# A change to a kernel

A Trainium2 kernel in raw Bass. Each change is traced through the code before it is run; then its result is given, and at the end why.

## The inputs

From the reference program:

~~~python
kernel_name = 'mk_seq_postln_d1_jaxref_r8_615207'
_drawn_inputs = setup_inputs
def setup_inputs(seed: int=0):
    np.random.seed(seed)
    _w = jnp.asarray
    def _L0_attn_setup():
        import jax, jax.numpy as jnp
        import numpy as np
        from jax import lax
        D_MODEL = 128
        N_HEADS = 8
        D_HEAD = 64
        D_INNER = N_HEADS * D_HEAD
        B, T = (4, 512)
        LN_EPS = 1e-05
        NORM_EPS = 1e-12
        key = jax.random.key(seed)
        ks = jax.random.split(key, 6)
        s_proj = (2.0 / (D_MODEL + D_INNER)) ** 0.5
        x = jax.random.normal(ks[0], (B, T, D_MODEL), jnp.float32)
        Wq = jax.random.normal(ks[1], (D_MODEL, D_INNER), jnp.float32) * s_proj
        Wk = jax.random.normal(ks[2], (D_MODEL, D_INNER), jnp.float32) * s_proj
        Wv = jax.random.normal(ks[3], (D_MODEL, D_INNER), jnp.float32) * s_proj
        Wa = jax.random.normal(ks[4], (D_MODEL, D_INNER), jnp.float32) * s_proj
        ba = jnp.full((D_INNER,), 3.0, jnp.float32)
        Wo = jax.random.normal(ks[5], (D_INNER, D_MODEL), jnp.float32) * s_proj
        gamma = jnp.ones((D_MODEL,), jnp.float32)
        beta = jnp.zeros((D_MODEL,), jnp.float32)
        return {'x': x, 'Wq': Wq, 'Wk': Wk, 'Wv': Wv, 'Wa': Wa, 'ba': ba, 'Wo': Wo, 'gamma': gamma, 'beta': beta}
    _L0_attn_in = _L0_attn_setup()
    def _L0_ffn_setup():
        import jax, jax.numpy as jnp
        import numpy as np
        H = 128
        F = 512
        E = 8
        K = 2
        B, S = (2, 128)
        key = jax.random.key(seed)
        k0, k1, k2, k3, k4 = jax.random.split(key, 5)
        s = 0.02
        x = jax.random.normal(k0, (B, S, H), dtype=jnp.float32)
        Wr = jax.random.normal(k1, (E, H), dtype=jnp.float32) * s
        W1 = jax.random.normal(k2, (E, H, F), dtype=jnp.float32) * s
        W3 = jax.random.normal(k3, (E, H, F), dtype=jnp.float32) * s
        W2 = jax.random.normal(k4, (E, F, H), dtype=jnp.float32) * s
        return {'x': x, 'Wr': Wr, 'W1': W1, 'W2': W2, 'W3': W3}
    _L0_ffn_in = _L0_ffn_setup()
    _d = {'L0_attn_x': _L0_attn_in['x'], 'L0_attn_Wq': _L0_attn_in['Wq'], 'L0_attn_Wk': _L0_attn_in['Wk'], 'L0_attn_Wv': _L0_attn_in['Wv'], 'L0_attn_Wa': _L0_attn_in['Wa'], 'L0_attn_ba': _L0_attn_in['ba'], 'L0_attn_Wo': _L0_attn_in['Wo'], 'L0_attn_gamma': _L0_attn_in['gamma'], 'L0_attn_beta': _L0_attn_in['beta'], 'L0_ffn_Wr': _L0_ffn_in['Wr'], 'L0_ffn_W1': _L0_ffn_in['W1'], 'L0_ffn_W2': _L0_ffn_in['W2'], 'L0_ffn_W3': _L0_ffn_in['W3']}
    _x0 = _d['L0_attn_x']
    _d['L0_attn_x'] = jax.random.normal(jax.random.fold_in(jax.random.key(seed), 1), (16, 256, 128), dtype=_x0.dtype)
    del _x0
    return _d
def setup_inputs(seed=0):
    import zlib
    import numpy as np
    out = dict(_drawn_inputs(seed))
    spreads = {'L0_attn_ba': (3.0, 0.2), 'L0_attn_gamma': (1.0, 0.2), 'L0_attn_beta': (0.0, 0.1)}
    factors = {'L0_ffn_Wr': 7.781, 'L0_ffn_W1': 6.858, 'L0_ffn_W2': 6.834, 'L0_ffn_W3': 6.823}
    for name, (base, spread) in spreads.items():
        noise = np.random.default_rng([zlib.crc32(name.encode()), seed]).standard_normal(out[name].shape)
        drawn = base * np.exp(spread * noise) if base else spread * noise
        out[name] = jnp.asarray(drawn.astype(out[name].dtype))
    for name, factor in factors.items():
        out[name] = (out[name] * factor).astype(out[name].dtype)
    return out
~~~

## The kernel

This version passes the check below. Parts that the changes do not touch are left out, as marked.

~~~python
import math
from contextlib import ExitStack
import concourse.bass as bass
import concourse.mybir as mybir
P = 128
F32 = mybir.dt.float32
I32 = mybir.dt.int32
F32R = mybir.dt.float32r
ALU = mybir.AluOpType
ACT = mybir.ActivationFunctionType
AXIS = mybir.AxisListType
LN_EPS = 1e-5
# ... lines 13 to 17 left out
def at_least(eng, sem, count):
    if isinstance(count, int) and count <= 0:
        return
    eng.wait_ge(sem, count)
def build(nc, x, wq, wk, wv, wa, ba_t, wo, gamma, beta, wr_t, w1, w2, w3, out):
    B, T, D = x.shape
    DI = wq.shape[1]
# ... lines 25 to 30 left out
    NT = B * T
    TPB = T // P
    NTILES = NT // P
    BLK = 512
    TB = BLK // P
    NBLK = NT // BLK
# ... lines 37 to 50 left out
    with ExitStack() as ctx:
# ... lines 52 to 70 left out
        earlier = sb("earlier", [P, P])
# ... lines 72 to 94 left out
        wq_parts, wk_parts, wv_parts, wa_parts = ((sb_att(n + "_hi", [P, DI], F32R), sb_att(n + "_lo", [P, DI], F32R))
# ... lines 96 to 101 left out
        s_wa, s_wq, s_wk, s_wv, s_wo, s_wr = (sem(n + "_loaded") for n in ("wa", "wq", "wk", "wv", "wo", "wr"))
# ... lines 103 to 108 left out
        s_fill, s_pads, s_turn = sem("empty_rows_filled"), sem("empty_tiles_sent"), sem("pool_turn")
        s_sent = sem("rows_sent")
        m_first, m_pad, m_table = sem("m_first"), sem("m_pad"), sem("m_table")
        s_bn = sem("ln0_stats")
        s_ag = sem("ln0_aggregated")
        s_rs = sem("ln0_rstd")
        s_xh = sem("ln0_normalised")
        s_xt = sem("ln0_transposed")
        s_xn_whole = sem("xn_written")
        s_xn = sem("xn_split")
        s_w_high = sem("attention_weights_high")
        s_ws = sem("attention_weights_split")
        z_ready, q_ready, k_ready = sem("z_ready"), sem("q_ready"), sem("k_ready")
        v_ready, ss_ready = sem("v_ready"), sem("ss_ready")
        at_ready, av_done, o_ready, y_ready = sem("at_ready"), sem("av_done"), sem("o_ready"), sem("y_ready")
        z_done = sem("z_done")
        e_done, sp_done, sq_done = sem("e_done"), sem("sp_done"), sem("sq_done")
        eq_done, ek_done, o_copied = sem("eq_done"), sem("ek_done"), sem("o_copied")
        l_done, qd_done, kd_done = sem("l_done"), sem("qd_done"), sem("kd_done")
        masked, rn_done, vs_done = sem("masked"), sem("rn_done"), sem("vs_done")
        ss_done = sem("ss_done")
        y_done, rng_done = sem("y_done"), sem("rng_done")
        xs_done, lc_raw, lc_done = sem("xs_done"), sem("lc_raw"), sem("lc_done")
        s_fl = sem("flag_steps")
        s_flag_sum = sem("flag_sum")
        s_flag = sem("flag_ready")
        def load_table(number):
            nc.scalar.add_instruction(mybir.InstLoadActFuncSet(
                act_func_set_id=number, name=nc.get_next_instruction_name(),
                engine=mybir.EngineType.Activation, ins=[], outs=[]))
        def product(out, x_parts, w_parts):
            for k, (a, b) in enumerate(((0, 0), (0, 1), (1, 0))):
                mm = nc.tensor.matmul(out, x_parts[a], w_parts[b], start=k == 0, stop=k == 2)
            return mm
        def join_halves(dve, st, mean, var, tmp, done, base):
            nc.vector.tensor_tensor(mean[:], st[:, :, 1], st[:, :, 4], ALU.add).then_inc(done, 1)
            nc.vector.tensor_tensor(tmp[:], st[:, :, 1], st[:, :, 4], ALU.subtract).then_inc(done, 1)
            nc.vector.tensor_tensor(var[:], st[:, :, 2], st[:, :, 5], ALU.add).then_inc(done, 1)
            dve.wait_ge(done, base + 3)
            nc.vector.tensor_scalar(mean[:], mean[:], 0.5, None, ALU.mult).then_inc(done, 1)
            nc.vector.scalar_tensor_tensor(tmp[:], tmp[:], 0.25, tmp[:], ALU.mult, ALU.mult).then_inc(done, 1)
            dve.wait_ge(done, base + 5)
            nc.vector.scalar_tensor_tensor(var[:], var[:], 1.0 / D, tmp[:], ALU.mult, ALU.add).then_inc(done, 1)
        with nc.Block() as block, ExitStack() as c1:
            def sb1(name, shape, dt=F32):
                return c1.enter_context(nc.sbuf_tensor(name, shape, dt))
            def ps1(name, shape):
                return c1.enter_context(nc.psum_tensor(name, shape, F32))
            xs = sb1("xs_hi", [P, 2, T], F32R), sb1("xs_lo", [P, 2, T], F32R)
            sp = sb1("sp", [P, G, T])
            lsum = sb1("lsum", [P, G, T])
            lc = sb1("lc", [P, G, T])
            eq = lsum
            ek = lc
            k2 = sp
            qd = sb1("qd", [P, 2, G, T])
            kd = sb1("kd", [P, 2, G, T])
            vs = sb1("vs", [P, 2, TPB, DI])
            ss = sb1("ss", [P, TPB, H])
            rn = sb1("rn", [P, TPB, H])
            am = sb1("am", [P, 4, 3 * P])
            ob = sb1("ob", [P, G, T])
            NX = 4
            XT, BPX = NTILES // NX, NBLK // NX
            st0 = sb1("st0", [P, NTILES, 6])
            mean0, var0, rs0, tmp0 = (sb1(n, [P, NTILES]) for n in ("mean0", "var0", "rs0", "tmp0"))
            pA = ps1("pA", [P, G, T])
            pB = ps1("pB", [P, G * T])
            pAT = [ps1(f"pAT{i}", [P, 512]) for i in range(2)]
            pO = [ps1(f"pO{i}", [P, HG, T]) for i in range(2)]
            turned = [pO[a][:].rearrange("p h t -> p (h t)") for a in range(BPX)]
            pV = pB[:, :].rearrange("p (n c) -> p n c", n=TPB)
            pQ = pB[:, :].rearrange("p (g t) -> p g t", g=G)
            pSS = pAT[1][:, 0:TPB * H].rearrange("p (n h) -> p n h", n=TPB)
            pY = pAT[0][:, 0:TPB * D].rearrange("p (n d) -> p n d", n=TPB)
            def rows(loop_engine, step):
                step(0, 0)
                step(1, 1)
                with loop_engine.Fori(1, B // 2 - 1) as j:
                    step(2 * j, 0)
# ... lines 189 to 194 stand in the diff
                return (qd, kd)[blk // 2 % 2][:, 1].rearrange("p g t -> p (g t)")[:, blk % 2 * BLK:(blk % 2 + 1) * BLK]
            def of_part(n):
                return slice(n * XT, (n + 1) * XT)
            def is_last(i):
                return isinstance(i, int) and i == B - 1
            @block.sync
            def _(sync):
                for n in range(NX):
                    sync.dma_start(x_sb[:, of_part(n), :], x_d[:, of_part(n), :]).then_inc(s_x[n], 16)
                sync.dma_start(raw[3], wv).then_inc(s_wv, 16)
                sync.dma_start(wo_sb[:], wo.rearrange("(g p) d -> p g d", p=P)).then_inc(s_wo, 16)
                sync.dma_start(wr_sb[:], wr_t).then_inc(s_wr, 16)
                sync.dma_start(w1_lo[:].bitcast(F32), w1.rearrange("e h f -> h e f")).then_inc(s_wm, 16)
                sync.dma_start(w2_sb[:], w2.rearrange("e (c p) h -> p e c h", p=P)).then_inc(s_wm, 16)
            @block.tensor
            def _(pe):
                def turn_x(n):
                    for a in range(BPX):
                        blk = n * BPX + a
                        pe.wait_ge(s_xh, TB * (blk + 1))
                        at_least(pe, s_xn_whole, 2 * (blk - BPX + 1))
                        for t in range(TB):
                            mm = nc.tensor.transpose(turned[a][:, t * P:(t + 1) * P], y_sb[:, blk * TB + t, :], ident[:])
                        mm.then_inc(s_xt, 1)
                def project(dst, w, b):
                    for g in range(G):
                        mm = product(dst[:, g, :], [part[:, g * P:(g + 1) * P] for part in w],
                                     [part[:, bass.ds(b * T, T)] for part in xn])
                    return mm
                def gates(b):
                    at_least(pe, kd_done, b)
                    project(pA, wa_parts, b).then_inc(z_ready, 1)
                def queries(b):
                    at_least(pe, vs_done, b)
                    project(pQ, wq_parts, b).then_inc(q_ready, 1)
                def keys(b):
                    pe.wait_ge(z_done, G * (b + 1))
                    project(pA, wk_parts, b).then_inc(k_ready, 1)
                def v_norms(b, p):
                    pe.wait_ge(qd_done, b + 1)
                    pe.wait_ge(xs_done, 2 * (b + 1))
                    for n in range(TPB):
                        mm = product(pV[:, n, :], [part[:, p, n * P:(n + 1) * P] for part in xs],
                                     [part[:] for part in wv_parts])
                    mm.then_inc(v_ready, 1)
                    pe.wait_ge(sq_done, b + 1)
                    at_least(pe, masked, H * b)
                    for n in range(TPB):
                        for g in range(G):
                            mm = nc.tensor.matmul(pSS[:, n, :], k2[:, g, n * P:(n + 1) * P], head_sel[:, g, :],
                                                  start=g == 0, stop=g == G - 1)
                    mm.then_inc(ss_ready, 1)
                def scores(b, p, h):
                    if h == 0:
                        pe.wait_ge(kd_done, b + 1)
                        pe.wait_ge(qd_done, b + 1)
                        at_least(pe, y_done, b)
                    elif h == 1:
                        pe.wait_ge(ss_done, b + 1)
                    else:
                        pe.wait_ge(masked, H * b + h - 1)
                    g, r = h // HG, slice(DH * (h % HG), DH * (h % HG) + DH)
                    at = pAT[h % 2]
                    nc.tensor.matmul(at[:, 0:T], kd[r, p, g, 0:P], qd[r, p, g, :], start=True, stop=True)
                    nc.tensor.matmul(at[:, T:T + P], kd[r, p, g, P:T], qd[r, p, g, P:T],
                                     start=True, stop=True).then_inc(at_ready, 1)
                def values(b, p, h):
                    if h == 0:
                        pe.wait_ge(vs_done, b + 1)
                        at_least(pe, o_copied, 2 * b - 1)
                    if h == H // 2:
                        at_least(pe, o_copied, 2 * b)
                    pe.wait_ge(masked, H * b + h + 1)
                    g, r = h // HG, slice(DH * (h % HG), DH * (h % HG) + DH)
                    o = pO[g // 2][r, g % 2, :]
                    nc.tensor.matmul(o, vs[:, p, 0, h * DH:(h + 1) * DH], am[:, h % 4, 0:T],
                                     start=True, stop=False, skip_group_check=True)
                    mm = nc.tensor.matmul(o[:, P:T], vs[:, p, 1, h * DH:(h + 1) * DH], am[:, h % 4, T:T + P],
                                          start=False, stop=True, skip_group_check=True)
                    mm.then_inc(av_done, 1)
                def project_out(b):
                    pe.wait_ge(o_copied, 2 * b + 2)
                    pe.wait_ge(masked, H * b + H - 1)
                    for n in range(TPB):
                        for g in range(G):
                            mm = nc.tensor.matmul(pY[:, n, :], ob[:, g, n * P:(n + 1) * P], wo_sb[:, g, :],
                                                  start=g == 0, stop=g == G - 1)
                    mm.then_inc(y_ready, 1)
# ... lines 283 to 289 stand in the diff
                queries(0)
                pe.wait_ge(s_ws, 3)
                keys(0)
                turn_x(2)
                pe.wait_ge(s_const, CONSTS)
# ... lines 295 to 303 stand in the diff
                    scores(i, p, 1)
                    if not is_last(i):
                        queries(i + 1)
                    for h in range(H):
                        values(i, p, h)
                        if h + 2 < H:
                            scores(i, p, h + 2)
                        if h == 0 and not is_last(i):
                            keys(i + 1)
                    if not is_last(i):
                        v_norms(i + 1, 1 - p)
                    project_out(i)
                rows(pe, step)
            @block.scalar
            def _(act):
                act.dma_start(raw[0], wa).then_inc(s_wa, 16)
                act.dma_start(gamma_sb[:], gamma.rearrange("(p a) -> p a", a=1)).then_inc(s_affine, 16)
                act.dma_start(beta_sb[:], beta.rearrange("(p a) -> p a", a=1)).then_inc(s_affine, 16)
                act.dma_start(ba_sb[:], ba_t).then_inc(s_affine, 16)
                act.dma_start(raw[1], wq).then_inc(s_wq, 16)
                act.dma_start(raw[2], wk).then_inc(s_wk, 16)
                act.dma_start(w3_lo[:].bitcast(F32), w3.rearrange("e h f -> h e f")).then_inc(s_wm, 16)
                load_table(EXP_LN_SET)
                def deviations(n):
                    tl = of_part(n)
                    act.wait_ge(s_ag, 6 * (n + 1))
                    nc.scalar.activation(rs0[:, tl], var0[:, tl], ACT.Ln, bias=eps_sb[:, 0:1]).then_inc(s_rs, 1)
                    act.wait_ge(s_rs, 2 * n + 1)
                    nc.scalar.activation(rs0[:, tl], rs0[:, tl], ACT.Exp, scale=-0.5).then_inc(s_rs, 1)
                def write_xn(n):
                    for a in range(BPX):
                        blk = n * BPX + a
                        act.wait_ge(s_xt, blk + 1)
                        at_least(act, s_xn, blk - 3)
# ... lines 338 to 343 stand in the diff
                    act.wait_ge(e_done, b + 1)
                    nc.scalar.activation(sp[:], sp[:], ACT.Ln, bias=1.0).then_inc(sp_done, 1)
                def squares(b):
                    act.wait_ge(k_ready, b + 1)
                    act.wait_ge(l_done, b + 1)
                    nc.scalar.activation(k2[:], pA[:], ACT.Square).then_inc(sq_done, 1)
                def decays(b):
                    act.wait_ge(lc_done, b + 1)
                    nc.scalar.activation(eq[:], lc[:], ACT.Exp, scale=-1.0).then_inc(eq_done, 1)
                    act.wait_ge(rng_done, b + 1)
                    act.wait_ge(eq_done, b + 1)
                    nc.scalar.activation(ek[:], lc[:], ACT.Exp).then_inc(ek_done, 1)
                def norms(b):
                    act.wait_ge(ss_done, b + 1)
                    at_least(act, vs_done, b)
                    nc.scalar.activation(rn[:], ss[:], ACT.Ln, scale=SS_SCALE).then_inc(rn_done, 1)
                    act.wait_ge(rn_done, 2 * b + 1)
                    nc.scalar.activation(rn[:], rn[:], ACT.Exp, scale=-0.5, bias=log_scale[:, 0:1]).then_inc(rn_done, 1)
                def copy_out(b, j):
                    act.wait_ge(av_done, H * b + 4 * (j + 1))
                    if j == 0:
                        at_least(act, y_ready, b)
# ... lines 366 to 384 stand in the diff
                        squares(i + 1)
                        decays(i + 1)
                    copy_out(i, 0)
                    copy_out(i, 1)
                    if not is_last(i):
                        norms(i + 1)
                rows(act, step)
            @block.gpsimd
            def _(pool):
                nc.gpsimd.memset(ident[:], 0.0).then_inc(s_id0, 1)
                nc.gpsimd.memset(eps_sb[:], LN_EPS).then_inc(s_id0, 1)
                pool.wait_ge(s_id0, 2)
                nc.gpsimd.affine_select(out=ident[:], in_=ident[:], compare_op=ALU.not_equal, fill=1.0,
                                        base=0, pattern=[[-1, P]], channel_multiplier=1).then_inc(s_id, 1)
                nc.gpsimd.memset(causal[:], 1.0).then_inc(s_const0, 1)
                nc.gpsimd.memset(head_sel[:], 1.0).then_inc(s_const0, 1)
                nc.gpsimd.memset(ones_col[:], 1.0).then_inc(s_const0, 1)
                nc.gpsimd.memset(keep[:], 1.0).then_inc(s_const0, 1)
                nc.gpsimd.memset(log_scale[:], 0.5 * math.log(SS_SCALE)).then_inc(s_const0, 1)
                nc.gpsimd.iota(iota_i[:], pattern=[[1, E]], base=-E, channel_multiplier=0).then_inc(s_iota, 1)
                nc.gpsimd.memset(earlier[:], 1.0).then_inc(s_const0, 1)
                nc.gpsimd.memset(all_ones[:], 1.0).then_inc(s_const0, 1)
                nc.gpsimd.memset(ones8[:], 1.0).then_inc(s_const0, 1)
                nc.gpsimd.memset(empty[:], 0.0).then_inc(s_const0, 1)
                nc.gpsimd.iota(made_i[:], pattern=[[P, TOPK * NTILES + 1]], base=0, channel_multiplier=1).then_inc(s_iota, 1)
                nc.gpsimd.iota(table_i[:], pattern=[[1, NSLOT]], base=0, channel_multiplier=0).then_inc(s_iota, 1)
                nc.gpsimd.iota(lane_i[:], pattern=[[0, 1]], base=0, channel_multiplier=1).then_inc(s_iota, 1)
                pool.wait_ge(s_const0, 9)
                for c in (0, 2):
                    tri = causal[:, c * P:(c + 1) * P]
                    nc.gpsimd.affine_select(out=tri, in_=tri, compare_op=ALU.is_ge, fill=0.0,
                                            base=0, pattern=[[1, P]], channel_multiplier=-1).then_inc(s_const, 1)
                nc.gpsimd.affine_select(out=head_sel[:], in_=head_sel[:], compare_op=ALU.is_ge, fill=0.0,
                                        base=0, pattern=[[P, G], [-DH, H]],
                                        channel_multiplier=1).then_inc(s_const, 1)
                pool.wait_ge(s_const, 3)
                nc.gpsimd.affine_select(out=head_sel[:], in_=head_sel[:], compare_op=ALU.is_ge, fill=0.0,
                                        base=DH - 1, pattern=[[-P, G], [DH, H]],
                                        channel_multiplier=-1).then_inc(s_const, 1)
                nc.gpsimd.memset(keep[:, :, 0:1], 0.0).then_inc(s_const, 1)
                nc.gpsimd.affine_select(out=earlier[:], in_=earlier[:], compare_op=ALU.is_ge, fill=0.0,
                                        base=-1, pattern=[[1, P]], channel_multiplier=-1).then_inc(s_const, 1)
                pool.wait_ge(s_iota, 4)
                nc.gpsimd.tensor_copy(iota8[:], iota_i[:]).then_inc(s_const, 1)
                nc.gpsimd.tensor_copy(tile_no[:], table_i[:]).then_inc(s_const, 1)
                nc.gpsimd.tensor_copy(lane_f[:], lane_i[:]).then_inc(s_const, 1)
                nc.gpsimd.tensor_copy(empty[:, D + 1:D + 2], made_i[:, TOPK * NTILES:TOPK * NTILES + 1]).then_inc(s_const, 1)
                nc.gpsimd.tensor_copy(made_to[:].rearrange("p k n -> p (k n)"), made_i[:, 0:TOPK * NTILES]).then_inc(s_const, 1)
                pool.wait_ge(s_const, 11)
                nc.gpsimd.tensor_scalar(expert_no[:], iota8[:], float(E), None, ALU.add).then_inc(s_const, 1)
                nc.gpsimd.tensor_scalar(tile_edge[:], tile_no[:], float(P), None, ALU.mult).then_inc(s_const, 1)
                pool.wait_ge(s_const, 13)
# ... lines 437 to 447 stand in the diff
                        pool.wait_ge(s_xn_whole, 2 * (blk + 1))
                        nc.gpsimd.tensor_tensor(xn[1][:, c], whole(blk), xn[0][:, c].bitcast(F32),
                                                ALU.subtract).then_inc(s_xn, 1)
                def prepare(b, p):
# ... lines 452 to 469 stand in the diff
            @block.vector
            def _(dve):
                flat = "p g t -> p (g t)"
                def statistics(n):
                    tl = of_part(n)
                    dve.wait_ge(s_x[n], 16)
                    for t in range(n * XT, (n + 1) * XT):
                        nc.vector.bn_stats(st0[:, t, :], x_sb[:, t, :]).then_inc(s_bn, 1)
                    dve.wait_ge(s_bn, XT * (n + 1))
                    join_halves(dve, st0[:, tl], mean0[:, tl], var0[:, tl], tmp0[:, tl], s_ag, 6 * n)
                def normalise(n):
                    dve.wait_ge(s_rs, 2 * (n + 1))
# ... lines 482 to 487 stand in the diff
                    for g in range(G):
                        nc.vector.tensor_scalar(sp[:, g, :], pA[:, g, :], ba_sb[:, g:g + 1], GATE_FLOOR,
                                                ALU.add, ALU.max).then_inc(z_done, 1)
                def scan(b, p):
                    dve.wait_ge(sp_done, b + 1)
                    at_least(dve, qd_done, b)
                    nc.vector.tensor_tensor_scan(lsum[:].rearrange(flat), keep[:].rearrange(flat),
                                                 sp[:].rearrange(flat), 0.0, ALU.mult, ALU.add).then_inc(l_done, 1)
                def centre(b, p):
                    dve.wait_ge(l_done, b + 1)
                    at_least(dve, kd_done, b)
                    for g in range(G):
                        nc.vector.tensor_scalar(lc[:, g, :], lsum[:, g, :], lsum[:, g, P - 1:P], DECAY_LIMIT,
                                                ALU.subtract, ALU.min).then_inc(lc_raw, 1)
                    dve.wait_ge(lc_raw, G * (b + 1))
                    nc.vector.tensor_scalar(lc[:], lc[:], -DECAY_LIMIT, None, ALU.max).then_inc(lc_done, 1)
                def decay_q(b, p):
                    dve.wait_ge(q_ready, b + 1)
                    dve.wait_ge(eq_done, b + 1)
                    at_least(dve, at_ready, H * (b - 1))
                    nc.vector.tensor_tensor(qd[:, p], pQ, eq[:], ALU.mult).then_inc(qd_done, 1)
                def decay_k(b, p):
                    dve.wait_ge(sq_done, b + 1)
                    dve.wait_ge(ek_done, b + 1)
                    nc.vector.tensor_tensor(kd[:, p], pA[:], ek[:], ALU.mult).then_inc(kd_done, 1)
                def note_range(b, p):
                    dve.wait_ge(lc_done, b + 1)
                    nc.vector.tensor_copy(rng_sb[:, bass.ds(b, 1), :, :].rearrange("p a g e -> p (a g) e"),
                                          lc[:, :, 0:T:T - 1]).then_inc(rng_done, 1)
                def scale_v(b, p):
                    dve.wait_ge(ss_ready, b + 1)
                    at_least(dve, rn_done, 2 * b)
                    nc.vector.tensor_scalar(ss[:], pSS, NORM_EPS ** 2, None, ALU.max).then_inc(ss_done, 1)
                    dve.wait_ge(rn_done, 2 * b + 2)
                    dve.wait_ge(v_ready, b + 1)
                    at_least(dve, av_done, H * (b - 1))
                    nc.vector.tensor_tensor(vs[:, p].rearrange("p n (h d) -> p (n h) d", h=H),
                                            pB[:, :].rearrange("p (m d) -> p m d", d=DH),
                                            rn[:].rearrange("p n h -> p (n h)").unsqueeze(2).to_broadcast([P, TPB * H, DH]),
                                            ALU.mult).then_inc(vs_done, 1)
                def mask(b, h):
                    dve.wait_ge(at_ready, H * b + h + 1)
                    at_least(dve, av_done, H * b + h - 3)
                    nc.vector.tensor_tensor(am[:, h % 4, :], pAT[h % 2][:, 0:3 * P], causal[:],
                                            ALU.mult).then_inc(masked, 1)
                def residual(b):
                    dve.wait_ge(y_ready, b + 1)
                    nc.vector.scalar_tensor_tensor(y_sb[:, bass.ds(TPB * b, TPB), :], x_sb[:, bass.ds(TPB * b, TPB), :],
                                                   2.0, pY, ALU.mult, ALU.add).then_inc(y_done, 1)
                def step(i, p):
                    between = {-1: [gate_logits], 1: [scan], 2: [centre, note_range],
                               4: [decay_q], 5: [decay_k], 7: [scale_v]}
                    for h in range(-1, H):
                        if h >= 0:
                            mask(i, h)
                        if not is_last(i):
                            for stage_of_next in between.get(h, []):
                                stage_of_next(i + 1, 1 - p)
                    residual(i)
# ... lines 547 to 556 stand in the diff
                centre(0, 0)
                note_range(0, 0)
                normalise(2)
                decay_q(0, 0)
                decay_k(0, 0)
                normalise(3)
                scale_v(0, 0)
                rows(dve, step)
                dve.wait_ge(rng_done, B)
                nc.vector.tensor_tensor(rng_sb[:], rng_sb[:], rng_sb[:], ALU.mult).then_inc(s_fl, 1)
                dve.wait_ge(s_fl, 1)
                nc.vector.tensor_scalar(rng_sb[:], rng_sb[:], DECAY_LIMIT ** 2, None, ALU.is_lt).then_inc(s_fl, 1)
                dve.wait_ge(s_fl, 2)
                nc.vector.tensor_reduce(flag_f[:, 0:1], rng_sb[:].rearrange("p b g e -> p (b g e)"), AXIS.X,
                                        ALU.min).then_inc(s_fl, 1)
        with nc.Block() as block, ExitStack() as c2:
            pF = c2.enter_context(nc.psum_tensor("pF", [P, 512], F32))
            @block.tensor
            def _(pe):
                pe.wait_ge(s_fl, 3)
                nc.tensor.matmul(pF[0:1, 0:1], flag_f[:, 0:1], ones_col[:], start=True, stop=True).then_inc(s_flag_sum, 1)
            @block.vector
            def _(dve):
                dve.wait_ge(s_flag_sum, 1)
                nc.vector.tensor_copy(flag_i[0:1, :], pF[0:1, 0:1]).then_inc(s_flag, 1)
        with nc.Block() as block, ExitStack() as c3:
            def sb3(name, shape):
                return c3.enter_context(nc.sbuf_tensor(name, shape, F32))
            g_a = sb3("g_a", [P, T])
            g_k2 = sb3("g_k2", [P, T])
            g_q = sb3("g_q", [P, T])
            g_v = sb3("g_v", [P, T])
            g_n = sb3("g_n", [P, T])
            g_k = sb3("g_k", [P, T])
            g_kv, g_s, g_qs = sb3("g_kv", [P, T]), sb3("g_s", [P, T]), sb3("g_qs", [P, T])
            g_o = sb3("g_o", [P, G, T])
            same_head = sb3("same_head", [P, P])
            spread = sb3("spread", [P, HG, DH])
            place = sb3("place", [P, P])
            window = sb3("window", [P, 3 * DH])
            pz, pk, pq, pv, pn, pb, po, py = (c3.enter_context(nc.psum_tensor(f"g_p{n}", [P, 512], F32))
                                              for n in "zkqvnboy")
            g_const, g_proj, g_act, g_ss = sem("g_const"), sem("g_proj"), sem("g_act"), sem("g_ss")
            g_clamped, g_norm, g_in = sem("g_clamped"), sem("g_norm"), sem("g_in")
            g_sel, g_row, g_kv_done, g_s_done = sem("g_sel"), sem("g_row"), sem("g_kv_done"), sem("g_s_done")
            g_qs_done, g_summed, g_out = sem("g_qs_done"), sem("g_summed"), sem("g_out")
            g_y, g_y_done, g_z = sem("g_y"), sem("g_y_done"), sem("g_z")
            def out_of_range(eng):
                eng.wait_ge(s_flag, 1)
                return eng.If(eng.value_load(flag_i[0:1, 0:1]) < P)
            @block.gpsimd
            def _(pool):
                with out_of_range(pool):
                    nc.gpsimd.memset(same_head[:], 0.0).then_inc(g_const, 1)
                    nc.gpsimd.memset(window[:], 0.0).then_inc(g_const, 1)
                    pool.wait_ge(g_const, 2)
                    for hh in range(HG):
                        r = slice(hh * DH, hh * DH + DH)
                        nc.gpsimd.memset(same_head[r, r], 1.0).then_inc(g_const, 1)
                        nc.gpsimd.memset(window[r, DH * (1 + hh):DH * (1 + hh) + 1], 1.0).then_inc(g_const, 1)
            @block.tensor
            def _(pe):
                with out_of_range(pe):
                    pe.wait_ge(g_const, 2 + 2 * HG)
                    with pe.Fori(0, B) as b:
                        for g in range(G):
                            n = G * b + g
                            for dst, w in ((pz, wa_parts), (pk, wk_parts), (pq, wq_parts), (pv, wv_parts)):
                                mm = product(dst[:, 0:T], [part[:, g * P:(g + 1) * P] for part in w],
                                             [part[:, bass.ds(b * T, T)] for part in xn])
                            mm.then_inc(g_proj, 1)
                            pe.wait_ge(g_act, 4 * (n + 1))
                            nc.tensor.matmul(pn[:, 0:T], same_head[:], g_k2[:], start=True, stop=True).then_inc(g_ss, 1)
                            pe.wait_ge(g_in, n + 1)
                            def column(i, start, stop):
                                m = DH * n + i
                                pe.wait_ge(g_sel, 2 * (m + 1))
                                nc.tensor.matmul(pb[:, 0:T], spread[:].rearrange("p h d -> p (h d)"), g_v[:],
                                                 start=True, stop=True).then_inc(g_row, 1)
                                pe.wait_ge(g_qs_done, m + 1)
# ... lines 637 to 650 left out
            def _(act):
                with out_of_range(act):
                    with act.Fori(0, B) as b:
                        for g in range(G):
# ... lines 655 to 659 left out
                            nc.scalar.copy(g_q[:], pq[:, 0:T]).then_inc(g_act, 1)
                            nc.scalar.copy(g_v[:], pv[:, 0:T]).then_inc(g_act, 1)
# ... lines 662 to 708 left out
        with nc.Block() as block, ExitStack() as c4:
# ... lines 710 to 769 left out
            def _(act):
# ... lines 771 to 777 left out
                def copy_turned(n):
                    at_least(act, m_logits, n)
                    for a in range(2):
                        act.wait_ge(m_xt, 2 * n + a + 1)
                        nc.scalar.copy(x1T[:, a * HALF * P:(a + 1) * HALF * P], pT[a][:]).then_inc(m_x1T, 1)
                def second_rows(n):
                    tl = slice(n * TG, (n + 1) * TG)
                    nc.scalar.copy(stage[:, 1, tl, 0:D], stage[:, 0, tl, 0:D]).then_inc(m_x1b, 1)
# ... lines 786 to 789 left out
                for n in range(NG):
# ... lines 791 to 796 left out
                    for high, whole in parts(n):
                        nc.scalar.copy(high, whole.bitcast(F32)).then_inc(m_hi, 1)
# ... lines 799 to 823 left out
            def _(dve):
                def normalise(n):
# ... lines 826 to 831 left out
                    for t in range(n * TG, (n + 1) * TG):
                        nc.vector.tensor_scalar(stage[:, 0, t, 0:D], y_sb[:, t, :], mean[:, t:t + 1], rs[:, t:t + 1],
                                                ALU.subtract, ALU.mult).then_inc(m_x1, 1)
                def route(n):
# ... lines 836 to 846 left out
                    then(nc.vector.tensor_tensor(probs[:], logits(n), over(low[:]), ALU.subtract))
# ... lines 848 to 867 left out
                    for c, (high, whole) in enumerate(parts(n)):
                        dve.wait_ge(m_hi, 2 * n + c + 1)
                        nc.vector.tensor_tensor(whole, whole.bitcast(F32), high.bitcast(F32), ALU.subtract).then_inc(m_lo, 1)
                    dve.wait_ge(m_ranks, n + 1)
                    then(nc.vector.tensor_tensor_scan(upto[:].rearrange("p e t -> p (e t)"), restart[:].rearrange("p e t -> p (e t)"), total, 0.0, ALU.mult, ALU.add))
                    then(nc.vector.tensor_tensor(base[:].rearrange("p e t -> p (e t)"), upto[:].rearrange("p e t -> p (e t)"), total, ALU.subtract))
# ... lines 874 to 898 left out
                then(nc.vector.tensor_tensor(count[:], next_row[:], first_row[:], ALU.subtract))
# ... lines 900 to 903 left out
                then(nc.vector.tensor_tensor(tiles_from[:], tiles_to[:], ntile[:], ALU.subtract))
# ... lines 905 to 909 left out
                then(nc.vector.tensor_tensor(mine[:], mine[:], work[:], ALU.subtract))
# ... lines 911 to 913 left out
                then(nc.vector.tensor_tensor(work[:], num, each(tiles_from[:]), ALU.subtract))
                then(nc.vector.tensor_scalar(work[:], work[:], float(P), None, ALU.mult))
                then(nc.vector.tensor_tensor(work[:], work[:], each(first_row[:]), ALU.add))
                then(nc.vector.tensor_scalar(work[:], work[:], float(EMPTY_ROW), None, ALU.subtract))
# ... lines 918 to 921 left out
        with nc.Block() as block, ExitStack() as c5:
# ... lines 923 to 952 left out
            def tile(j, r, turn, by):
                if isinstance(j, int) and j + by >= NSLOT:
# ... lines 955 to 1018 left out
            def _(act):
                def high_x(j, r):
                    act.wait_ge(t_turned, j + 1)
                    at_least(act, t_up, j - 1)
                    nc.scalar.copy(x_hi[:, r % 2, :], pX[:, 0:P]).then_inc(t_x_hi, 1)
# ... lines 1024 to 1027 left out
                def copy_hidden(j, r):
                    act.wait_ge(t_ht, j + 1)
                    at_least(act, t_down, j - 1)
                    nc.scalar.copy(hT[:, r % 2], pH[:]).then_inc(t_hT, 1)
# ... lines 1032 to 1043 left out
            def _(dve):
                def low_x(j, r):
                    dve.wait_ge(t_x_hi, j + 1)
                    at_least(dve, t_up, j - 1)
                    nc.vector.tensor_tensor(x_lo[:, r % 2, :], pX[:, 0:P], x_hi[:, r % 2, :].bitcast(F32),
                                            ALU.subtract).then_inc(t_x_lo, 1)
# ... lines 1050 to 1088 left out
        with nc.Block() as block, ExitStack() as c6:
# ... lines 1090 to 1095 left out
            f_load = [sem(f"f_load{n}") for n in range(NBLK)]
# ... lines 1097 to 1102 left out
            def _(sp):
                made_v = made_d[0:TOPK * NT, :].rearrange("(k n p) d -> p k n d", p=P, k=TOPK)
                for n in range(NBLK):
# ... lines 1106 to 1108 left out
                for n in range(NBLK):
                    sp.wait_ge(f_fo, TB * (n + 1))
                    sp.dma_start(out_d[:, n * TB:(n + 1) * TB, :], fo[:, n % 4]).then_inc(f_out[n % 4], 16)
                for k in range(4):
                    sp.wait_ge(f_out[k], 16 * (NBLK // 4))
            @block.gpsimd
            def _(pool):
                for n in range(NBLK):
# ... lines 1117 to 1120 left out
            def _(act):
# ... lines 1122 to 1128 left out
                for n in range(NBLK):
                    if n + 1 < NBLK:
# ... lines 1131 to 1138 left out
            def _(dve):
# ... lines 1140 to 1150 left out
                for n in range(NBLK):
                    if n + 1 < NBLK:
# ... lines 1153 to 1180 left out
~~~

## The check

Each version is built for the chip and then run in the instruction-level simulator with its race detector on. The run must end, and the outputs must be finite and agree with the reference within bounds. A version can fail by a data race, a semaphore race, a deadlock, NaN or inf, wrong values, a read of memory that it has not written, or a refusal by the build. The simulator fills memory that was never written with NaN and refuses most reads of bytes that still belong to an earlier tile.

## Change 1, to the kernel above

~~~diff
--- before.py
+++ after.py
@@ -189,6 +189,7 @@
                     step(2 * j + 1, 1)
                 step(B - 2, 0)
                 step(B - 1, 1)
+            w_parts = wa_parts, wq_parts, wk_parts, wv_parts
             raw = [am[:].rearrange("p h c -> p (h c)")[:, k * DI:(k + 1) * DI] for k in range(3)]
             raw.append(ob[:].rearrange("p g t -> p (g t)")[:, 0:DI])
             def whole(blk):
@@ -283,7 +284,7 @@
                 pe.wait_ge(s_id, 1)
                 turn_x(0)
                 pe.wait_ge(s_ws, 1)
-                pe.wait_ge(s_xn, BPX)
+                pe.wait_ge(s_xn, 1)
                 gates(0)
                 turn_x(1)
                 pe.wait_ge(s_ws, 2)
@@ -295,9 +296,10 @@
                 pe.wait_ge(s_ws, 4)
                 v_norms(0, 0)
                 turn_x(3)
-                pe.wait_ge(s_xn, NBLK)
                 pe.wait_ge(s_wo, 16)
                 def step(i, p):
+                    if isinstance(i, int) and i == 1:
+                        pe.wait_ge(s_xn, NBLK)
                     if not is_last(i):
                         gates(i + 1)
                     scores(i, p, 0)
@@ -338,6 +340,9 @@
                         for to in (xn[0][:, blk * BLK:(blk + 1) * BLK], whole(blk)):
                             nc.scalar.activation(to, turned[a], ACT.Identity,
                                                  scale=gamma_sb[:, 0:1], bias=beta_sb[:, 0:1]).then_inc(s_xn_whole, 1)
+                def weights_high(n):
+                    act.wait_ge((s_wa, s_wq, s_wk, s_wv)[n], 16)
+                    nc.scalar.copy(w_parts[n][0][:], raw[n]).then_inc(s_w_high, 1)
                 def gates(b):
                     act.wait_ge(z_done, G * (b + 1))
                     nc.scalar.activation(sp[:], sp[:], ACT.Exp, scale=-1.0).then_inc(e_done, 1)
@@ -366,19 +371,23 @@
                     nc.scalar.copy(ob[:, 2 * j:2 * j + 2, :], pO[j][:]).then_inc(o_copied, 1)
                 act.wait_ge(s_id0, 2)
                 deviations(0)
+                weights_high(0)
                 deviations(1)
+                weights_high(1)
                 act.wait_ge(s_affine, 16 * 3)
                 write_xn(0)
+                weights_high(2)
                 deviations(2)
                 write_xn(1)
+                weights_high(3)
                 gates(0)
                 squares(0)
                 deviations(3)
                 write_xn(2)
                 decays(0)
-                write_xn(3)
                 act.wait_ge(s_const, CONSTS)
                 norms(0)
+                write_xn(3)
                 def step(i, p):
                     if not is_last(i):
                         gates(i + 1)
@@ -437,11 +446,6 @@
                 nc.gpsimd.tensor_scalar(first_row[:], expert_no[:], float(PART), None, ALU.mult).then_inc(s_const, 1)
                 pool.wait_ge(s_const, 14)
                 nc.gpsimd.dma_start(rows_d[EMPTY_ROW:NROWS, :], empty[:]).then_inc(s_fill, 16)
-                def split(n, w, loaded):
-                    pool.wait_ge(loaded, 16)
-                    nc.gpsimd.tensor_copy(w[0][:], raw[n]).then_inc(s_w_high, 1)
-                    pool.wait_ge(s_w_high, n + 1)
-                    nc.gpsimd.tensor_tensor(w[1][:], raw[n], w[0][:].bitcast(F32), ALU.subtract).then_inc(s_ws, 1)
                 def split_xn(n):
                     for blk in range(n * BPX, (n + 1) * BPX):
                         c = slice(blk * BLK, (blk + 1) * BLK)
@@ -452,18 +456,14 @@
                     at_least(pool, v_ready, b - 1)
                     for to, part in zip(xs, xn):
                         nc.gpsimd.tensor_copy(to[:, p, :], part[:, bass.ds(b * T, T)].bitcast(F32)).then_inc(xs_done, 1)
-                split(0, wa_parts, s_wa)
                 split_xn(0)
-                split(1, wq_parts, s_wq)
-                split(2, wk_parts, s_wk)
                 split_xn(1)
-                split(3, wv_parts, s_wv)
-                pool.wait_ge(s_xn, BPX)
+                pool.wait_ge(s_xn, 1)
                 prepare(0, 0)
+                prepare(1, 1)
                 split_xn(2)
                 split_xn(3)
                 pool.wait_ge(s_xn, NBLK)
-                prepare(1, 1)
                 with pool.Fori(1, B // 2) as j:
                     prepare(2 * j, 0)
                     prepare(2 * j + 1, 1)
@@ -482,6 +482,10 @@
                     for t in range(n * XT, (n + 1) * XT):
                         nc.vector.tensor_scalar(y_sb[:, t, :], x_sb[:, t, :], mean0[:, t:t + 1], rs0[:, t:t + 1],
                                                 ALU.subtract, ALU.mult).then_inc(s_xh, 1)
+                def weights_low(n):
+                    dve.wait_ge(s_w_high, n + 1)
+                    nc.vector.tensor_tensor(w_parts[n][1][:], raw[n], w_parts[n][0][:].bitcast(F32),
+                                            ALU.subtract).then_inc(s_ws, 1)
                 def gate_logits(b, p):
                     dve.wait_ge(z_ready, b + 1)
                     at_least(dve, ss_ready, b)
@@ -547,10 +551,14 @@
                 statistics(0)
                 statistics(1)
                 normalise(0)
+                weights_low(0)
+                weights_low(1)
                 statistics(2)
                 normalise(1)
+                weights_low(2)
                 dve.wait_ge(s_affine, 16 * 3)
                 gate_logits(0, 0)
+                weights_low(3)
                 statistics(3)
                 dve.wait_ge(s_const, CONSTS)
                 scan(0, 0)
~~~

### Trace

1. Hunks in order.
   - A tuple `w_parts` is added.
   - PE: `s_xn` wait goes from `BPX` to 1 before `gates(0)`.
   - PE: the `s_xn >= NBLK` wait moves from before `rows` into `step` at `i == 1`.
   - ACT: `weights_high` is added; it reads `raw[n]`, writes the high weights and increments `s_w_high`.
   - ACT prologue: four calls are placed, and `write_xn(3)` moves behind `norms(0)`.
   - Pool: `split` is removed with its load waits and `s_w_high` wait. The wait before `prepare(0, 0)` becomes 1, and `prepare(1, 1)` moves ahead of `split_xn(2)` and `split_xn(3)`.
   - DVE: `weights_low` is added (writes the low weights, increments `s_ws`), with four calls.

2. Sizes: B=16, T=256, so NT=4096, NTILES=32, TB=4, NBLK=8, XT=8, BPX=2. Block k holds batches 2k and 2k+1. `turned[0]` and `turned[1]` are views of `pO[0]` and `pO[1]`, each 2*256 fp32, 2048 bytes per partition, one bank's worth.

3. Weights. ACT waits for the load semaphore of n in the order wa, wq, wk, wv, copies `raw[n]`, and increments `s_w_high`. DVE waits for n+1, which orders both the load and the high part before its subtract. `s_ws` reaches 1, 2, 3, 4 from one engine, matching the PE waits before gates, queries, keys and norms. The operands are SBUF on ACT and DVE, which is legal. Old readers of `raw` on Pool are gone. Reuse of `am` by `mask` follows `at_ready`, which follows PE's wait for `s_ws >= 4` and therefore every weight read. Reuse of `ob` by `copy_out` follows PE `values` through `av_done`, also after `s_ws >= 4`. This part closes.

4. Could the new prologue order lock up? `gates(0)` on PE needs `s_ws >= 1` and `s_xn >= 1`. These need ACT `weights_high(0)`, DVE `weights_low(0)`, ACT `write_xn(0)` and Pool's block 0, and all of them precede anything that needs `z_ready`. DVE `weights_low(2)` needs ACT `weights_high(2)`, after `write_xn(0)`, whose `s_xt` values 1 and 2 come from `turn_x(0)`. `gate_logits(0, 0)` then feeds ACT `gates(0)`, placed after `weights_high(3)`, which waits only for a load. `norms(0)` needs `ss_done` from `scale_v(0, 0)`; that comes after `normalise(3)`, and `deviations(3)` is already issued on ACT. Before its `rn_done` wait `scale_v` issues `ss_done`. `turn_x(3)` needs `s_xn_whole` values 10 and 12, both supplied by `write_xn(2)`, ahead of `norms(0)`. No cycle appears.

5. Is `s_xn >= 1` enough for batch 0? Pool increments `s_xn` once per block, in block order, after `s_xn_whole >= 2 * (blk + 1)`. Value 1 means columns 0:512 of both parts are written. `gates(0)` reads 0:256, and step 0 reads 256:512 for `gates(1)`, `queries(1)` and `keys(1)`. Step 1 first touches 512:768, after the moved wait for 8. `prepare(0, 0)` and `prepare(1, 1)` also read only block 0. `v_norms(1, 1)` waits for `xs_done >= 4`, which both prepares supply. The reads of xn close.

6. The removed wait before `rows` also stood between `write_xn(3)` and `values` on the `pO` banks. `write_xn(3)` runs `nc.scalar.activation(to, turned[a], ...)` for blocks 6 and 7, two reads per bank. Does anything order those reads before PE's first write in step 0, `o = pO[g // 2][r, g % 2, :]`?
   - For b=0, h=0, `values` waits for `vs_done >= 1`; its `o_copied` threshold is -1, so no wait is emitted. It also waits for `masked >= 1`.
   - `vs_done` 1 comes from `scale_v(0, 0)`, which needs `rn_done >= 2`. ACT gives that in `norms(0)`, now before `write_xn(3)`.
   - `masked` 1 comes from `mask(0, 0)`, which waits for `at_ready >= 1` from PE `scores(0, 0, 0)`. That needs `kd_done >= 1` and `qd_done >= 1`, both from ACT work before `write_xn(3)`.
   - `scores(0, 0, 1)` adds `ss_done >= 1`; `gates(1)` adds `kd_done >= 1`; `queries(1)` adds `vs_done >= 1`. DVE's `gate_logits(1)` adds only `z_ready` and `ss_ready`.

   None of these depends on an increment of `write_xn(3)`. Its `s_xn_whole` values 13 to 16 reach PE only through `s_xn >= 8`, which now stands at `i == 1`. PE may therefore write `pO[0]` while ACT is reading it for block 6. The Trainium skill's PSUM page says a TensorE write and a ScalarE read on one bank and quadrant collide, with no arbitration; same bytes or not does not matter. This is an unordered access pair.

7. The scratch `whole(blk)` lies in `qd[:, 1]` for blocks 4 and 5, and in `kd[:, 1]` for 6 and 7. Pool reads it in `split_xn(2)` and `split_xn(3)`. `decay_q(1, 1)` and `decay_k(1, 1)` overwrite those halves in DVE's step 0. Their waits are `q_ready >= 2`, `eq_done >= 2`, `sq_done >= 2` and `ek_done >= 2`. ACT's work for batch 1 does follow `write_xn(3)`, but that function waits only for `s_xn` values 3 and 4. Reads of blocks 4 to 7 on Pool (`s_xn` 5 to 8) stay unordered with the DVE writes. A second race, later in step 0.

8. Scratch reuse inside the prologue: `write_xn(2)` overwrites blocks 0 and 1 after `s_xn` 1 and 2, and `write_xn(3)` overwrites 2 and 3 after 3 and 4. Those thresholds cover the earlier Pool reads. The `turned` banks are reused by `turn_x` only after `s_xn_whole` shows the older pair read. Both hold.

9. Forecast: arithmetic, space and operand kinds give no earlier refusal, and no deadlock was found. The unordered ACT read of `pO` in `write_xn(3)` against PE `values(0, 0, 0)` is met first, with Pool's `whole` reads against `decay_q` and `decay_k` behind it. Wrong values would depend on timing, but the missing order is present on every schedule, so a race report is expected.

Verdict before the run: it fails with a data race (chance of passing: 4 in 100).

### Result

The version failed with a data race.

~~~text
PsumBankConflict: PSUM bank conflict (core 0): PE WRITE(pO0) and the earlier Activation READ(pO0) both use PSUM bank 6, partitions 0-31, and nothing orders them: the earlier instruction is Activation instruction #40 and engine PE is only synchronized with Activation instructions through #38.
Prior Instruction I-997 : ACT Activation out=[dt.float32@kd_set+1024:[[2048, 128], [1, 512]]] in=[dt.float32@pO0_set:[[512, 128], [1, 512]], dt.float32@beta_sb_set:[[1, 128], [1, 1]], dt.float32@gamma_sb_set:[[1, 128], [1, 1]], 0] func=ActivationFunctionType.Identity  update:S[xn_written]++1
Current Instruction I-206 :  PE Matmult wait:S[masked]>=1 out=[dt.float32@pO0_set:[[512, 64], [1, 256]]] in=[dt.float32@am_set:[[1536, 128], [1, 256]], dt.float32@vs_set:[[2048, 128], [1, 64]]] start_tensor_calc=True stop_tensor_calc=False tile_size=(128, 64) tile_position=(0, 0) 
~~~

## Why change 1 failed

Another version passed the same check. Against the failing version:

~~~diff
--- before.py
+++ after.py
@@ -306,6 +306,8 @@
                     scores(i, p, 1)
                     if not is_last(i):
                         queries(i + 1)
+                    if isinstance(i, int) and i == 0:
+                        pe.wait_ge(s_xn_whole, 2 * NBLK)
                     for h in range(H):
                         values(i, p, h)
                         if h + 2 < H:
@@ -506,6 +508,8 @@
                     dve.wait_ge(lc_raw, G * (b + 1))
                     nc.vector.tensor_scalar(lc[:], lc[:], -DECAY_LIMIT, None, ALU.max).then_inc(lc_done, 1)
                 def decay_q(b, p):
+                    if isinstance(b, int) and b == 1:
+                        dve.wait_ge(s_xn, NBLK)
                     dve.wait_ge(q_ready, b + 1)
                     dve.wait_ge(eq_done, b + 1)
                     at_least(dve, at_ready, H * (b - 1))
~~~

The message names a PE write in `values(0, 0, 0)` (`wait:S[masked]>=1`, out `pO0`) and the ACT read of `turned[0]` for block 6 in `write_xn(3)`, whose output is `kd_set+1024`, the scratch `whole(6)`.

The change moves `write_xn(3)` behind `norms(0)` and moves `pe.wait_ge(s_xn, NBLK)` to step 1. PE's waits in step 0 before its first `pO` write (`kd_done`, `qd_done`, `ss_done`, `vs_done`, `masked >= 1`) then reach back only to ACT work up to `norms(0)`. Nothing in them depends on `write_xn(3)`.

The passing kernel had two protections: `s_xn >= 8` before `rows`, which reaches ACT through Pool's `s_xn_whole` waits, and `write_xn(3)` ahead of `norms(0)`, which feeds `vs_done`.

The repair's PE wait for `s_xn_whole >= 2 * NBLK`, that is 16, follows all four ACT activations of `write_xn(3)`, so it cures the pair.

Its DVE wait `s_xn >= 8` in `decay_q` for batch 1 orders Pool's reads of the scratch in `qd` and `kd` before `decay_q` and the later `decay_k`. That race was not run to a report.

The deciding rule is from the message, and the Trainium skill's PSUM page agrees: a TensorE write and a ScalarE read on one bank and quadrant collide without arbitration. By that page, an overlap on trn2 raises the `PSUM_COLLISION` error, and a colliding read mostly gets wrong data.

The trace in hindsight. Step 6 decided it: it walked PE's waits before the first `pO` write and found none reaching `write_xn(3)`. The message names that pair. The recount agrees: block 6 uses `turned[0]`, increments 13 to 16 come from `write_xn(3)`, and the `o_copied` threshold is -1.

Step 7 named a second race, Pool's `whole` reads against `decay_q(1, 1)` and `decay_k(1, 1)`. No report shows it, but the passing version adds a DVE wait for `s_xn >= 8` there, so that version does not have it. The pass also bears out, for the simulator, that the remaining reorderings build no cycle.

To carry over. When a wait is moved later or a producer's call is moved behind another, list every PSUM bank and scratch half that the moved work still reads, and check that each first new writer has a wait chain reaching that read.
